# A change to a kernel

A Trainium2 kernel in Tile. Each change is traced through the code before it is run; then its result is given, and at the end why.

## The inputs

From the reference program:

~~~python
kernel_name = 'mk_gnn_resnorm_d4_gnn_r16_f1b5cd'
~~~

The reference program's inputs, by name, type and shape:

~~~text
x: float32 [6250, 160]
src: int32 [100000]
dst: int32 [100000]
edge_attr_16: float32 [100000, 16]
edge_attr_3: float32 [100000, 3]
edge_attr_4: float32 [100000, 4]
edge_attr_64: float32 [100000, 64]
node_vec1: float32 [6250, 1]
L0_gnn_gamma_s: float32 [64]
L0_gnn_beta_s: float32 [64]
L0_gnn_gamma_v: float32 [32]
L0_gnn_Ws_src: float32 [64, 64]
L0_gnn_Wv_src: float32 [32, 32]
L0_gnn_Ws_dst: float32 [64, 64]
L0_gnn_Wv_dst: float32 [32, 32]
L0_gnn_W_rbf: float32 [16, 224]
L0_gnn_W_alpha: float32 [96, 64]
L0_gnn_alpha_dot: float32 [1, 4, 16]
L0_gnn_Ws_val: float32 [96, 64]
L0_gnn_Wv_val: float32 [128, 32]
L0_gnn_Wg: float32 [64, 32]
L0_gnn_w2_ss: float32 [64]
L0_gnn_w2_sv: float32 [64]
L0_gnn_w2_vs: float32 [32]
L0_gnn_w2_vv0: float32 [32]
L0_gnn_w2_vv1: float32 [32]
L0_gnn_Ws_vlin: float32 [96, 64]
L0_gnn_Wv_vlin: float32 [128, 32]
L0_gnn_Wps: float32 [64, 64]
L0_gnn_Wpv: float32 [32, 32]
L1_gnn_W_skip0: float32 [64, 96]
L1_gnn_W_skip1: float32 [32, 32]
L1_gnn_W_nl0: float32 [64, 64]
L1_gnn_W_nl1: float32 [32, 32]
L1_gnn_W_fc1: float32 [64, 64]
L1_gnn_W_fc2: float32 [64, 224]
L1_gnn_W_out_s: float32 [96, 96]
L1_gnn_W_out_v: float32 [128, 32]
L2_gnn_Wfc1: float32 [16, 64]
L2_gnn_Wfc2: float32 [64, 192]
L2_gnn_Wsc0: float32 [64, 64]
L2_gnn_Wsc1: float32 [32, 32]
L2_gnn_Wl1_0: float32 [64, 64]
L2_gnn_Wl1_1: float32 [32, 32]
L2_gnn_Wl2_s: float32 [96, 64]
L2_gnn_Wl2_v: float32 [96, 32]
L2_gnn_Wa: float32 [96, 1]
L3_gnn_lin1_ws: float32 [64, 64]
L3_gnn_lin1_wv: float32 [32, 32]
L3_gnn_fc_w1: float32 [64, 64]
L3_gnn_fc_w2: float32 [64, 224]
L3_gnn_sc_ws: float32 [64, 96]
L3_gnn_sc_wv: float32 [32, 32]
L3_gnn_lin2_ws: float32 [96, 96]
L3_gnn_lin2_wv: float32 [128, 32]
~~~

## The kernel

This version passes the check below. Parts that the changes do not touch are left out, as marked.

~~~python
import math
from contextlib import ExitStack
import concourse.bass as bass
import concourse.tile as tile
from concourse import mybir
from concourse._compat import with_exitstack
from concourse.bass import ds
from concourse.masks import make_identity
F32 = mybir.dt.float32
I32 = mybir.dt.int32
AF = mybir.ActivationFunctionType
ALU = mybir.AluOpType
AX = mybir.AxisListType
PSUM = bass.MemoryType.PSUM
DRAM = bass.MemoryType.DRAM
P = 128
CH = 56
JB = 7
NJ = 4
S, V = 64, 32
# ... lines 21 to 23 left out
GR = 8
WN = 64
WC = 3
WM = 32
# ... lines 28 to 40 left out
def kernel_body(ctx: ExitStack, tc: tile.TileContext, t: dict, out: bass.AP):
    nc = tc.nc
    vec, act, pe, pool = nc.vector, nc.scalar, nc.tensor, nc.gpsimd
# ... lines 44 to 49 left out
    class Grid:
        def __init__(self, n, cut=None):
            self.n, self.cut = n, cut or self
            self.blocks = [(sum(n[:b]), m) for b, m in enumerate(n)]
            self.place = [(b, j) for b, m in enumerate(n) for j in range(m)]
        def parts(self, b):
            j0, m = self.blocks[b]
            return [(j - j0, k, slice(j * P, (j + k) * P)) for j, k in self.cut.blocks if j0 <= j < j0 + m]
# ... lines 58 to 67 left out
    NCH = NIT * CH
# ... lines 69 to 71 left out
    NW0 = -(-NCH // WC)
    NBLK0 = NP // WM
    def late_at(b):
        j0, m = blocks[b]
        c = NCH if b == len(blocks) - 1 else min(NCH, -(-(j0 + m) * P * NCH // NP) + 2 * WC)
        return (c - 1) // (2 * WC) + LAG
    def ahead():
# ... lines 79 to 95 left out
        for b, (j0, m) in enumerate(lead.blocks):
# ... lines 97 to 101 left out
            for k, x in enumerate(("root", "invert", "scale", "save")):
# ... lines 103 to 113 left out
    before = const.tile([P, P], F32, name="before")
# ... lines 115 to 180 left out
    with tc.tile_pool(name="prep", bufs=1) as prep:
# ... lines 182 to 215 left out
        with tc.tile_pool(name="prep_ps", bufs=2, space=PSUM) as ps, tc.tile_pool(name="prep_sb", bufs=3) as sb:
            for c in range(0, NCH, P):
# ... lines 218 to 221 left out
                act.copy(yt[0:m, :], pt[0:m, :])
# ... lines 223 to 235 left out
    with tc.tile_pool(name="win", bufs=1) as sb, tc.tile_pool(name="winp", bufs=1, space=PSUM) as ps:
# ... lines 237 to 247 left out
        one = sb.tile([1, P], F32, name="one")
        vec.memset(one, 1.0)
        def first_nodes(o, b0, bad, n):
            fb = sb.tile([1, NCH], F32, name="fb")[:, 0:n]
            vec.tensor_scalar(fb, b0, -1.0, float(NP), ALU.mult, ALU.add)
            vec.tensor_mul(fb, fb, bad)
            vec.tensor_add(o, fb, b0)
# ... lines 255 to 265 left out
        pe.matmul(pb, one, fb2, start=True, stop=True)
# ... lines 267 to 269 left out
        for h in range(2):
            q = slice(h * WN, (h + 1) * WN)
# ... lines 272 to 294 left out
        def highest(b0, n, K):
            hi = [sb.tile([1, NCH], F32, name=f"hi{i}")[:, 0:n] for i in range(2)]
            vec.memset(hi[0][:, 0:K], -FAR)
            vec.tensor_copy(hi[0][:, K:], b0[:, 0 : n - K])
            step, i = K, 0
            while step < n:
                vec.tensor_copy(hi[1 - i][:, 0:step], hi[i][:, 0:step])
                vec.tensor_tensor(hi[1 - i][:, step:], hi[i][:, step:], hi[i][:, 0 : n - step], ALU.max)
                step, i = step * 2, 1 - i
# ... lines 304 to 323 left out
        b0 = bad[:, 0, 0:NW0]
        vec.tensor_copy(d, di.rearrange("p a c -> p (a c)"))
        vec.tensor_copy(b0, d[0:1, 0:NCH:WC])
        hi = highest(b0, NW0, tab_n[2])
        vec.tensor_sub(bad[:, 1, 0:NW0], b0, hi)
        vec.tensor_scalar(bad[:, 1, 0:NW0], bad[:, 1, 0:NW0], float(WM), None, ALU.is_lt)
        pw = spread(bad, NW0)
        for h in range(4):
            pool.iota(li[h * WM : (h + 1) * WM, :], pattern=[[0, 1]], base=0, channel_multiplier=1)
        vec.tensor_copy(lane0, li)
        first_nodes(win0B, b0, bad[:, 1, 0:NW0], NW0)
        bd = sb.tile([P, NCH], F32, name="bd")
        vec.tensor_copy(bd[:, 0:NW0], pw[:, 1, 0:NW0])
        nb = sb.tile([P, NCH], F32, name="nb")
        for q in range(WC):
            m = -(-(NCH - q) // WC)
            dq = d[:, q:NCH:WC]
            bq, sq = nb[:, 0:m], r[:, 0:m]
            vec.tensor_sub(bq, dq, pw[:, 0, 0:m])
            vec.tensor_scalar(sq, bq, 0.0, None, ALU.is_lt)
            vec.tensor_scalar(bq, bq, float(WM), None, ALU.is_ge)
            vec.tensor_add(bq, bq, sq)
            vec.tensor_tensor(a[:, q:NCH:WC], bq, bd[:, 0:m], ALU.max)
        early = sb.tile([P, 1], F32, name="early")
        for b, (j0, m) in enumerate(blocks):
            c = min(NCH, (late_at(b) - LAG + 1) * 2 * WC)
            nxt = min(NCH, (late_at(b + 1) - LAG + 1) * 2 * WC) if b + 1 < len(blocks) else NCH
            if c < nxt:
                pool.memset(nb[:, c:nxt], float((j0 + m) * P))
        pool.memset(nb[:, 0 : min(NCH, (late_at(0) - LAG + 1) * 2 * WC)], 0.0)
        vec.tensor_tensor(r, d, nb, ALU.is_lt)
# ... lines 355 to 359 left out
        b0 = bad[:, 0, :]
        d = sb.tile([P, NCH], F32, name="d")
        vec.tensor_copy(d, di.rearrange("p a c -> p (a c)"))
        vec.tensor_copy(b0, d[0:1, :])
        hi = highest(b0, NCH, tab_n[0])
        vec.tensor_sub(bad[:, 1, :], b0, hi)
        vec.tensor_scalar(bad[:, 1, :], bad[:, 1, :], float(WM0), None, ALU.is_lt)
        pw = spread(bad, NCH)
        first_nodes(win0A, b0, bad[:, 1, :], NCH)
# ... lines 369 to 382 left out
        nb = sb.tile([P, NCH], F32, name="nb")
        vec.tensor_scalar(nb, pw[:, 0, 0:NCH], bf[:, 0:1], None, ALU.add)
        far = sb.tile([P, NCH], F32, name="far")
        vec.tensor_scalar(far, bd, -FAR, None, ALU.mult)
        vec.tensor_add(nb, nb, far)
        for g in range(4):
            q = slice(32 * g, 32 * g + 32)
            vec.tensor_copy(win0F[q, :], nb[q, g // 2 : NCH : 2])
        nb = sb.tile([P, NCH], F32, name="nb")
        vec.tensor_sub(nb, d, pw[:, 0, 0:NCH])
        vec.tensor_scalar(r, nb, 0.0, None, ALU.is_lt)
        vec.tensor_scalar(nb, nb, float(WM0), None, ALU.is_ge)
        vec.tensor_add(nb, nb, r)
        vec.tensor_tensor(a, nb, bd, ALU.max)
# ... lines 397 to 423 left out
        def __init__(self, ps, shared=0, name="nodes", grid=None):
# ... lines 425 to 431 left out
    def turned(sb, ps, x, name):
# ... lines 433 to 436 left out
        act.copy(xt, pt)
        return xt
    class Post:
# ... lines 440 to 444 left out
        def load(self, b):
            x = self.at["x", b] = self.sb.tile([P, NJ, F], F32, name="x", bufs=3 if self.lean else 5)
            for at, k_, q_ in self.grid.parts(b):
# ... lines 448 to 467 left out
        def save(self, b):
            for at, k_, q_ in self.grid.parts(b):
# ... lines 470 to 474 left out
    class Sums(Post):
# ... lines 476 to 478 left out
        def load(self, b):
            super().load(b)
            l, (j0, m) = self.l, self.grid.blocks[b]
            for k in range(tab_n[l]):
                for q, x in enumerate(tabs[l][k]):
                    n, w = x.shape[0], x.shape[2]
                    o = self.sb.tile([P, n, NJ * w], F32, name=f"tb{q}", bufs=2 if self.lean else {1: 9, 2: 6, 3: 6}[l])
                    for at, k_, q_ in self.grid.parts(b):
# ... lines 487 to 491 left out
            for at, k_, q_ in self.grid.parts(b):
                nc.sync.dma_start(sk[:, at : at + k_, :], by_part(skip[l][q_, :]))
            self.at["sk", b] = sk
        def begin(self, i):
# ... lines 496 to 504 left out
            for at, i, m in {2: [(288, slice(0, 1), 161), (0, slice(1, 4), 96)], 3: [(0, slice(0, 4), 160)]}[l]:
# ... lines 506 to 509 left out
        def turn(self, i):
# ... lines 511 to 521 left out
            for k0 in range(0, n, 4):
# ... lines 523 to 525 left out
                for k, (lo, m, *_) in enumerate(part):
                    m = P if k < full else m
                    pe.transpose(pt[0:m, k, :], xs[:, lo : lo + m], ident)
                act.copy(xt[:, k0 : k0 + full, :], pt[:, 0:full, :])
                if full < len(part):
                    m = part[-1][1]
                    act.copy(xt[0:m, k0 + full, :], pt[0:m, full, :])
        def out(self, i):
# ... lines 534 to 539 left out
            for k, (lo, m, m_w, at, first, last) in enumerate(self.w):
# ... lines 541 to 571 left out
    class Heads(Post):
        def __init__(self, sb, ps, w):
            super().__init__(sb, ps, w, 0)
        def load(self, b):
            j0, m = self.grid.blocks[b]
            q = slice(j0 * P, (j0 + m) * P)
# ... lines 578 to 619 left out
        def out(self, i):
# ... lines 621 to 630 left out
            act.copy(self.y(b)[:, j, :], po[:, 0:F])
# ... lines 632 to 680 left out
    class Pre0:
# ... lines 682 to 687 left out
        def out(self, i):
# ... lines 689 to 696 left out
            act.copy(self.at["f", b][:, :, j, :], po)
        def store(self, b):
            j0, m = self.grid.blocks[b]
            f = self.at.pop(("f", b))
            for k in range(2):
                for at, k_, q_ in self.grid.parts(b):
                    nc.sync.dma_start(by_part(feat[k][q_, :]), f[:, k, at : at + k_, :])
    class Pre:
# ... lines 705 to 710 left out
        def out(self, i):
# ... lines 712 to 729 left out
            for o, p_ in pairs:
                if l == 1:
                    act.copy(o, p_)
                else:
                    act.activation(o, p_, AF.Copy, scale=A[:, i : i + 1])
        def store(self, b):
            l, (j0, m) = self.l, self.grid.blocks[b]
            f, k = self.at.pop(("f", b))
            for at, k_, q_ in self.grid.parts(b):
# ... lines 739 to 749 left out
    def node_phase(post, pre):
# ... lines 751 to 753 left out
        with tc.manual_schedule():
            for b in range(2):
                post.load(b)
            for i in range(J + D + 2):
# ... lines 758 to 769 left out
                for b, (j0, m) in enumerate(grid.blocks):
# ... lines 771 to 775 left out
    class Woven:
        def __init__(self, post, pre):
            self.ops = {}
            for b, (j0, m) in enumerate(blocks):
# ... lines 780 to 783 left out
                for j in range(m):
                    for k, f in enumerate((post.begin, post.turn, post.out)):
# ... lines 786 to 790 left out
                for j in range(m):
                    for k, f in enumerate((pre.turn, pre.out)):
# ... lines 793 to 797 left out
        def step(self, s):
# ... lines 799 to 806 left out
            tp[:, :, 0:P].rearrange("p g (k c) -> p g k c", k=2), bc(fs, 2, 2), w[:, :, 0:P].rearrange("p g (k c) -> p g k c", k=2)
        )
        yield vec.tensor_mul(vb[:, :, :, 0:V], fv, wv(128))
        d = sb.tile([P, G, 3, V], F32, name="u_d", bufs=1)
        yield vec.tensor_mul(d, fv, bc(sh[:, :, 0:3], 3, V))
        yield vec.tensor_add(d[:, :, 0, :], d[:, :, 0, :], d[:, :, 1, :])
        yield vec.tensor_mul(
            tp[:, :, 320:384].rearrange("p g (i c) -> p g i c", i=2), d[:, :, 0:3:2, :], bc(w[:, :, 160:192], 2, 2)
        )
        q = sb.tile([P, G, 3, V], F32, name="u_q", bufs=1)
        yield vec.tensor_mul(q, fv, wv(192))
        e = sb.tile([P, G, 3, V], F32, name="u_e", bufs=1)
        yield vec.tensor_mul(d[:, :, 0:2, :], q[:, :, 1:3, :], bc(sh[:, :, 2:4], 3, V))
        vec.tensor_mul(d[:, :, 2, :], q[:, :, 0, :], bc(sh[:, :, 1], 2, V))
        yield vec.tensor_mul(e[:, :, 0, :], q[:, :, 2, :], bc(sh[:, :, 1], 2, V))
        yield vec.tensor_mul(e[:, :, 1:3, :], q[:, :, 0:2, :], bc(sh[:, :, 2:4], 3, V))
        yield vec.tensor_sub(vb[:, :, :, V : 2 * V], d, e)
    def gather(o, table, idx):
        pool.indirect_dma_start(
            out=o,
            out_offset=None,
            in_=table,
            in_offset=bass.IndirectOffsetOnAxis(ap=idx, axis=0),
        )
    def scatter_rows4(sb_, tables, first, x, op):
        at = 0
        for tab in tables:
            for i in range(tab.shape[0]):
                idx = first
                if i:
                    idx = sb_.tile([WM, 1], I32, name="idx")
                    vec.tensor_scalar(idx, first, i * NROWS, None, ALU.add)
                pool.indirect_dma_start(
                    out=tab.rearrange("i n w -> (i n) w"),
                    out_offset=bass.IndirectOffsetOnAxis(ap=idx, axis=0),
                    in_=x[at : at + WM, 0 : tab.shape[2]],
                    in_offset=None,
                    compute_op=op,
                )
                at += WM
    class Pair23:
        BLOCKS = {
            2: (10, [[(5, 1, 5)], [(0, 1, 3)], [(1, 1, 3)], [(1, 1, 2), (4, 1, 1)]]),
            3: (13, [[(8, 1, 5)], [(2, 1, 5)], [(0, 1, 5)], [(1, 1, 3), (5, 2, 2)]]),
        }
        def __init__(self, l, w, sb, ps, ns, gi, rel, y, e_at, rows, prs, os):
            self.l, self.w, self.sb, self.ps, self.ns = l, w, sb, ps, ns
            self.gi, self.rel, self.y, self.e_at, self.rows, self.prs, self.os = gi, rel, y, e_at, rows, prs, os
            self.n = sum(ns)
            self.mate, self.paired = None, False
            self.halves = [h for h in range(2) if ns[h]]
        def edges(self):
            nin, m = self.w["nin"], WC * P
            if self.mate:
                self.e = self.mate.e2[:, 1]
                return
            e = self.e2 = self.sb.tile([2 * nin, 2, m], F32, name="e", bufs=3)
            self.e = e[:, 0]
            for h in self.halves:
                q = slice(h * nin, (h + 1) * nin)
                if self.paired:
                    x = self.e_at(0, 4 * WC).rearrange("i (s h c) -> i s h c", s=2, h=2)
                    nc.sync.dma_start(e[q], x[:, :, h, :])
                else:
                    nc.sync.dma_start(e[q, 0, 0 : self.ns[h] * P], self.e_at(h * WC, self.ns[h]))
        def bases(self):
            _, self.base = nc.values_load_multi_w_load_instructions(
                self.rows, engines=(mybir.EngineType.SP,), min_val=0, max_val=NP
            )
        def load(self):
            self.f = self.sb.tile([P, 2 * WC, F], F32, name="f", bufs=3)
            for c in range(self.n):
                yield gather(self.f[:, c, :], feat[self.l + 1][:, :], self.gi[:, c : c + 1])
        def hidden(self):
            w, m = self.w, self.ns[0] * P
            ph = self.ps.tile([P, 512], F32, name="ph", bufs=1)
            lo = self.ns[1] * P
            for q, k in ((slice(0, lo), 2 * w["nin"]), (slice(lo, m), w["nin"])):
                if q.start < q.stop:
                    pe.matmul(ph[:, q], w["w1"][0:k, :], self.e[0:k, q], start=True, stop=True)
# ... lines 887 to 901 stand in the diff
            oy4 = oy.rearrange("p c (i m) -> p c i m", i=4)[:, 0:n]
            eq = (bc(self.rel, 2, WM), bc(iota_n[:, 0:WM], 1, n), ALU.is_equal)
            if self.l == 2:
                vec.tensor_tensor(oy4[:, :, 0, :], *eq)
                vec.tensor_mul(oy4[:, :, 1:4, :], bc(oy4[:, :, 0, :], 2, 3), bc(self.y[:, :, 1:4], 3, WM))
            else:
                on = self.sb.tile([P, 2 * WC, WM], F32, name="on", bufs=2)
                vec.tensor_tensor(on[:, 0:n], *eq)
                vec.tensor_mul(oy4, bc(on[:, 0:n], 2, 4), bc(self.y, 3, WM))
        def products(self):
            l, n = self.l, self.n
            self.pr = next(self.prs)
            pr = self.pr[:, 0:n]
            f, ww = self.f[:, 0:n], self.ww[:, 0:n]
            fs, fv = f[:, :, 0:S], f[:, :, S:F].rearrange("p g (i c) -> p g i c", i=3)
            lo = 8 if l == 3 else 5
            pb = pr[:, :, 0 : (lo + 5) * V].rearrange("p g (b c) -> p g b c", c=V)
            wy = ww
            if l == 2:
                wy = self.sb.tile([P, 2 * WC, 96], F32, name="wy", bufs=1)[:, 0:n]
                vec.tensor_mul(wy, ww[:, :, 0:96], bc(self.y[:, :, 0], 2, 96))
            def pairs(b0, b1, y, w):
                vec.tensor_mul(pb[:, :, b0 : b1 + 1 : b1 - b0, :], fv[:, :, 0:3:2, :], bc(w, 2, 2))
                vec.tensor_mul(pb[:, :, y, :], fv[:, :, 1, :], w)
            if l == 3:
                vec.tensor_mul(pr[:, :, 2 * V : 4 * V], fs, ww[:, :, 96:160])
                pairs(6, 7, 0, ww[:, :, 160:192])
                pairs(1, 4, 5, ww[:, :, 192:224])
            else:
                vec.tensor_mul(pr[:, :, V : 3 * V], fs, ww[:, :, 96:160])
                pairs(0, 4, 3, ww[:, :, 160:192])
            vec.tensor_mul(pr[:, :, lo * V : (lo + 2) * V], fs, wy[:, :, 0:S])
# ... lines 934 to 957 stand in the diff
        def add_to(self, h):
            scatter_rows4(self.sb, tabs[self.l][h], self.rows[h], self.o[h], ALU.add)
    def edge_loop23(l, w, res, nodes):
        ft = {2: "es16T", 3: "ef64T"}[l]
        def rotating(sb, k):
            nb = Pair23.BLOCKS[l][0]
            ts = [sb.tile([P, 2 * WC, nb * V + (l == 2)], F32, name=f"pr{i}") for i in range(k)]
            if l == 2:
                for x in ts:
                    vec.memset(x[:, :, nb * V : nb * V + 1], 1.0)
            while True:
                yield from ts
        def rows_of(sb, k):
            ts = [sb.tile([P, 161 if l == 2 else 160], F32, name=f"o{i}") for i in range(k)]
            if l == 2:
                for x in ts:
                    vec.memset(x, 0.0)
            while True:
                yield from ts
        with ExitStack() as c0:
            sb = c0.enter_context(tc.tile_pool(name=f"sb{l}", bufs=1))
            ps = c0.enter_context(tc.tile_pool(name=f"ps{l}", bufs=1, space=PSUM))
            nsb = c0.enter_context(tc.tile_pool(name=f"nodes_in{l}", bufs=2))
            woven = Woven(*nodes(nsb, Banks(ps, 2)))
            prs = rotating(sb, 3)
            os = rows_of(sb, 8)
            xs = []
            NPAIR = -(-NW0 // 2)
            with tc.manual_schedule():
                for s in range(max(NPAIR + LAG, woven.n)):
                    if s < NPAIR:
                        c0 = s * 2 * WC
                        ns = [max(0, min(WC, NCH - c0 - h * WC)) for h in range(2)]
                        q = slice(c0, c0 + sum(ns))
                        def e_at(c, n, c0=c0):
                            return t[ft][:, (c0 + c) * P : (c0 + c + n) * P]
                        rows = win0B[:, 2 * s : 2 * s + 2]
                        x = Pair23(l, w, sb, ps, ns, res["src"][:, q], res["rel"][:, q], res["y"][:, q, 0:4], e_at, rows, prs, os)
                        if s % 2 and xs[s - 1].paired:
                            x.mate = xs[s - 1]
                        x.paired = c0 + 4 * WC <= NCH
                        xs.append(x)
                    x0, x1, x2, x3, _, x5, x6 = (xs[s - k] if 0 <= s - k < NPAIR else None for k in range(7))
                    load = x1.load() if x1 else iter(())
                    if x6:
                        x6.bases()
                        x6.write(0)
                    if x0:
                        x0.edges()
                    for _ in range(3):
                        next(load, None)
                    if x5:
                        x5.sums(0)
                    if x2:
                        x2.hidden()
                    if x5 and 1 in x5.halves:
                        x5.sums(1)
                    if x3:
                        x3.places()
                        x3.weights()
                        x3.products()
                    if x6 and 1 in x6.halves:
                        x6.write(1)
                    for _ in load:
                        pass
                    woven.step(s)
        with ExitStack() as c1:
            n = nc.values_load(todo0[0:1, 0:1], min_val=0, max_val=NIT)
            it = c1.enter_context(tc.For_i(0, n, 1))
            c2 = c1.enter_context(ExitStack())
            io = c2.enter_context(tc.tile_pool(name=f"late{l}", bufs=1))
            rows = ds(it * P, P)
            far = io.tile([P, CH], F32, name="far")
            nc.sync.dma_start(far, late0e[rows, :])
            si = io.tile([P, CH], I32, name="si")
            nc.sync.dma_start(si, t["src_col"][rows, :])
            y = io.tile([P, CH, 4], F32, name="y")
            nc.sync.dma_start(y, t["ea5"][rows, :].rearrange("p (c i) -> p c i", i=5)[:, :, 0:4])
            at = io.tile([P, 1], F32, name="at")
            vec.tensor_copy(at, lane0)
# ... lines 1038 to 1045 left out
            ri = sb.tile([WM, 1], I32, name="ri")
            vec.tensor_copy(ri, at[0:WM, :])
            vec.tensor_scalar(at, at, float(WM), None, ALU.add)
            for c0 in range(0, CH, 2 * WC):
                ns = [max(0, min(WC, CH - c0 - h * WC)) for h in range(2)]
                q = slice(c0, c0 + sum(ns))
                def e_at(c, n, c0=c0):
                    return t[ft][:, ds(it * (CH * P) + (c0 + c) * P, n * P)]
                x = Pair23(l, w, sb, ps, ns, si[:, q], rel[:, q], y[:, q, :], e_at, [ri, ri], prs, os)
# ... lines 1055 to 1069 left out
    class Group1:
# ... lines 1071 to 1075 left out
        def load(self):
# ... lines 1077 to 1081 left out
            if self.rel is None:
                self.dn = sb.tile([P, H * P], I32, name="dn", bufs=2)
                for h in range(2):
                    q = slice(h * WN, (h + 1) * WN)
# ... lines 1086 to 1099 left out
        def masks(self):
            sb, H = self.sb, GR // 2
            self.same = sb.tile([P, GR, P], F32, name="same", bufs=5)
# ... lines 1103 to 1106 left out
            else:
                on = sb.tile([P, H, 2, WN], F32, name="on", bufs=1)
# ... lines 1109 to 1115 left out
                act.copy(self.ot, pt)
            m = sb.tile([P, GR, P], F32, name="earlier", bufs=1)
# ... lines 1118 to 1120 left out
            r = sb.tile([P, GR], F32, name="row", bufs=1)
# ... lines 1122 to 1124 left out
        def hidden(self):
            ph = self.ps.tile([P, 512], F32, name="ph", bufs=1)
            pe.matmul(ph, self.w["w1"], self.e, start=True, stop=True)
            self.hid = self.sb.tile([P, 512], F32, name="hid", bufs=2)
            act.activation(self.hid, ph, AF.Relu)
        def features(self, c):
            if c == 0:
                self.fw = self.sb.tile([P, GR, F + 224], F32, name="fw", bufs=2)
            H, w2 = GR // 2, self.w["w2"]
            pf = [self.ps.tile([P, 512], F32, name="pf", bufs=2)[:, 0 : F + 224] for h in range(2)]
            for h in range(2):
                q = slice(h * S, (h + 1) * S)
                pe.matmul(pf[h][:, F:], self.hid[q, c * P : (c + 1) * P], w2[q, :], start=True, stop=True)
            for h in range(2):
                q = slice(h * WN, (h + 1) * WN)
                pe.matmul(pf[h][:, 0:F], self.ot[q, c * P : (c + 1) * P], self.xw[q, :], start=True, stop=True)
            for h in range(2):
                act.copy(self.fw[:, h * H + c, :], pf[h])
# ... lines 1143 to 1145 left out
        def turn(self, c):
# ... lines 1147 to 1150 left out
            act.copy(self.xts[c], pt)
# ... lines 1152 to 1159 left out
        def directed(self, p):
# ... lines 1161 to 1163 left out
            act.copy(lv[:, 0], z[:, :, 96:192])
            vec.tensor_mul(t_, bc(z[:, :, 192:224], 2, 3), bc(self.sh[:, 2 * p : 2 * p + 2, 0:3], 3, V))
            vec.tensor_add(lv[:, 1], t_.rearrange("p c i v -> p c (i v)"), z[:, :, 0:96])
        def sums(self, p):
# ... lines 1168 to 1173 left out
            act.copy(o, po[:, :, 0:192])
# ... lines 1175 to 1183 left out
    def edge_loop1(w, res, nodes):
        H = GR // 2
        tables = [x[0][0] for x in tabs[1]]
        with ExitStack() as c0:
# ... lines 1188 to 1208 left out
            with tc.manual_schedule():
                for u in range(min(AHEAD), 0):
                    ahead(u)
                for st in range(NG + 5):
                    if st < NG:
                        g = st
                        s = slice(g * GR, (g + 1) * GR)
# ... lines 1216 to 1262 left out
        with ExitStack() as c2:
# ... lines 1264 to 1277 left out
            at = io.tile([P, 1], F32, name="at")
# ... lines 1279 to 1289 left out
            for g in range(CH // GR):
                s = slice(g * GR, (g + 1) * GR)
# ... lines 1292 to 1310 left out
    class Window0:
        def __init__(self, w, sb, ps, n, k, radial, dst, gi, y, yc, ids, node_idx, rows, tps):
# ... lines 1313 to 1317 left out
            self.t, self.z, self.pa = {}, {}, {}
            self.f = self.xt = self.th = self.q = self.val = self.a = self.pz = self.po = None
            self.groups = [(g, c) for g, c in enumerate(ORDER0) if c < n]
# ... lines 1321 to 1332 left out
            self.on = self.sb.tile([P, 2, P], F32, name="on", bufs=3)
# ... lines 1334 to 1339 left out
        def ends(self):
            self.wf = self.ps.tile([P, WC0, 512], F32, name="wf", bufs=1)
            for g, c in self.groups:
                q = slice(32 * g, 32 * g + WM0)
                pe.matmul(self.wf[:, c, 0:F], self.on[q, c // 2, :], self.fw[q, :], start=True, stop=True)
        def weights(self):
            for g, c in self.groups:
                q = slice(32 * g, 32 * g + 32)
# ... lines 1348 to 1354 left out
        def product1(self, piece):
# ... lines 1356 to 1359 left out
            if piece == 0:
                vec.tensor_mul(o[:, :, 0:2, 0:S], bc(f[:, :, 0:S], 2, 2), w[:, :, 0:128].rearrange("p c (b k) -> p c b k", k=S))
            elif piece == 1:
                vec.tensor_mul(o[:, :, :, 96:P], fv, bc(w[:, :, 128:160], 2, 3))
            elif piece == 2:
# ... lines 1365 to 1381 left out
        def turned(self, c):
            if self.xt is None:
                self.xt = self.sb.tile([P, 3, WC0, P], F32, name="xt", bufs=2)
            act.copy(self.xt[:, :, c, :], self.t[c][:, 0 : 3 * P].rearrange("p (k e) -> p k e", k=3))
# ... lines 1386 to 1429 left out
        def channels(self):
            n, e = self.n, self.np * P
            self.cp = pt = self.bank()[:, 0:e]
            for h in range(2):
                q = slice(h * S, (h + 1) * S)
# ... lines 1435 to 1447 left out
            row = self.row = sb.tile([P, 2, HW], F32, name="row", bufs=6)
# ... lines 1449 to 1477 left out
            self.py = self.sb.tile([P, WC0, 4, S], F32, name="py", bufs=2)
            p = self.pe[:, 0 : n * S].rearrange("p (c m) -> p c m", m=S)
            vec.tensor_mul(self.py[:, 0:n], bc(p, 2, 4), bc(self.y, 3, S))
        def sums(self, p):
            self.pa[p] = pa = self.bank()
            for h in range(2):
                c = 2 * p + h
                py = self.py[:, c].rearrange("p i m -> p (i m)")
                pe.matmul(pa[:, h * 256 : (h + 1) * 256], self.val[:, c, 0:P], py, start=True, stop=True)
        def summed(self, p):
            if self.a is None:
                self.a = self.sb.tile([P, 2, 2, 8, 32], F32, name="a", bufs=2)
            act.copy(self.a[:, p], self.pa[p].rearrange("p (h k m) -> p h k m", h=2, k=8))
# ... lines 1491 to 1498 left out
        def summed_z(self):
# ... lines 1500 to 1502 left out
            act.copy(self.az[:, :, 0 : 2 * m], z)
# ... lines 1504 to 1539 left out
    class Radial:
        def __init__(self, sb, yb, parts, m):
            self.sb, self.yb, self.parts, self.m = sb, yb, parts, m
            self.yr = None
        def load(self, k):
            m = self.m
            if k not in self.parts:
# ... lines 1547 to 1550 left out
            e, y = self.parts[k]
# ... lines 1552 to 1554 left out
        def turn(self):
            m, yr, yb = self.m, self.yr, self.y
            for q in [slice(0, P)] if len(self.parts) == 4 else [slice(32 * g, 32 * g + 32) for g in self.parts]:
# ... lines 1558 to 1580 left out
    def edge_loop0(w, res):
        with tc.tile_pool(name="sb0", bufs=1) as sb, tc.tile_pool(name="ps0", bufs=1, space=PSUM) as ps:
# ... lines 1583 to 1614 left out
            def group(s):
# ... lines 1616 to 1619 left out
                return (
                    Radial(sb, yb, {g: (e[:, c::WC0, :], y[:, c::WC0, :]) for g, c in enumerate(ORDER0)}, m),
# ... lines 1622 to 1624 left out
            with tc.manual_schedule():
                for s in range(NST + max(x[0] for x in STEP0)):
                    if s < NST:
                        c0 = s * WC0
                        q = slice(c0, c0 + WC0)
# ... lines 1630 to 1644 left out
        with ExitStack() as c2:
# ... lines 1646 to 1669 left out
            tps, yb = rotating(sb, 1), with_ones(sb, 1, 1)
            flat = tabs[0][0][0].rearrange("i n w -> (i n) w")
            for c in range(CH):
                e = t["es16T"][:, ds(it * (CH * P) + c * P, P)].rearrange("i (c p) -> i c p", p=P)
                yrow = y_rows[ds(it * CH + c, 1), :].rearrange("(o c) p -> o c p", o=1)
                radial = Radial(sb, yb, {g: (e, yrow) for g, k in enumerate(ORDER0) if k < 2}, 1)
                dst = late0[ds(it * CH + c, 1), :].rearrange("(o c) p -> o c p", o=1)
                x = Window0(
                    w, sb, ps, 2, 0, radial, Ends(sb, [dst, dst], 1), [si[:, c : c + 1]] * 2, y[:, c, :, 0:4],
                    y[:, c, :, 1:6], ids, gi, None, tps,
                )
                old = sb.tile([P, HW], F32, name="old")
                gather(old, flat, gh)
                for name in (
                    "edges 0", "edges 1", "nodes", "radial_load", "radial_turn", "ends_load", "masks", "others", "ends",
                    "weights", "features", "dots", "dot 1", "dot 2", "product1 0", "product1 1", "product1 2", "product1 3",
                    "turn 0", "turned 0", "linear 0", "tanh 0", "directed 0", "turn 1", "turned 1", "linear 1", "tanh 1",
                    "directed 1", "crossed", "joined 0", "joined 1", "gates", "values", "gated", "channels", "leak", "leaky",
                    "scores", "largest", "negated", "exps", "denominators", "by_edge", "weighted", "sums 0", "summed 0",
                    "sums_z 0", "summed_z", "outputs 0", "even", "odd",
                ):
                    name, *arg = name.split()
                    arg = [old] if name in ("largest", "exps", "odd") else [int(k) for k in arg]
                    getattr(x, name)(*arg)
                pool.indirect_dma_start(
                    out=flat,
                    out_offset=bass.IndirectOffsetOnAxis(ap=gh, axis=0),
                    in_=x.row[:, 0, :],
                    in_offset=None,
                    compute_op=ALU.bypass,
                )
    def resident(wp):
        si = wp.tile([P, NIT, CH], I32, name="r_src")
        nc.sync.dma_start(si, t["src_col"].rearrange("(a p) c -> p a c", p=P))
        sf = wp.tile([P, NCH], F32, name="r_srcf")
        vec.tensor_copy(sf, si.rearrange("p a c -> p (a c)"))
        di = wp.tile([P, NIT, CH], I32, name="r_dst")
        nc.sync.dma_start(di, t["dst_col"].rearrange("(a p) c -> p a c", p=P))
        rel = wp.tile([P, NCH], F32, name="r_rel")
        vec.tensor_copy(rel, di.rearrange("p a c -> p (a c)"))
        fi = wp.tile([1, NW0], F32, name="r_first")
        vec.tensor_copy(fi, rel[0:1, 0:NCH:WC])
        one = wp.tile([1, P], F32, name="r_one")
        vec.memset(one, 1.0)
        with tc.tile_pool(name="r_ps", bufs=1, space=PSUM) as ps:
            pb = ps.tile([P, NW0], F32, name="r_pb")
            pe.matmul(pb, one, fi, start=True, stop=True)
            for q in range(WC):
                r = rel[:, q:NCH:WC]
                vec.tensor_sub(r, r, pb[:, 0 : r.shape[-1]])
        y = wp.tile([P, NCH, 4], F32, name="r_y")
        with tc.tile_pool(name="r_sb", bufs=1) as sb:
            y5 = sb.tile([P, NIT, CH * 5], F32, name="r_y5")
            nc.sync.dma_start(y5, t["ea5"].rearrange("(a p) m -> p a m", p=P))
            act.copy(y, y5.rearrange("p a (c i) -> p (a c) i", i=5)[:, :, 0:4])
            nc.sync.dma_start(y_l1.rearrange("(a p) m -> p a m", p=P), y.rearrange("p (a c) i -> p a (c i)", a=NIT))
        return {
            "src": si.rearrange("p a c -> p (a c)"),
            "srcf": sf,
            "rel": rel,
            "y": y,
        }
    res = resident(ctx.enter_context(tc.tile_pool(name="resident", bufs=1)))
    def edge_weights(wp, l):
        n = f"L{l}_gnn_"
        w1, w2 = {1: ("W_fc1", "W_fc2"), 2: ("Wfc1", "Wfc2"), 3: ("fc_w1", "fc_w2")}[l]
        nin, wn = (16, 192) if l == 2 else (64, 224)
        a = wp.tile([2 * nin, P], F32, name="w1")
        vec.memset(a, 0.0)
        b = wp.tile([P, wn], F32, name="w2")
        for h in range(2):
            q = slice(h * S, (h + 1) * S)
            nc.sync.dma_start(a[h * nin : (h + 1) * nin, q], t[n + w1])
            if l == 1:
                nc.sync.dma_start(b[q, :], t[n + w2])
            else:
                for to, lo, m in ((0, 0, S), (S, 128, V), (96, S, S), (160, 160, wn - 160)):
                    nc.sync.dma_start(b[q, to : to + m], t[n + w2][:, lo : lo + m])
        if l != 1:
            vec.tensor_scalar(b, b, 0.125, None, ALU.mult)
# ... lines 1750 to 1763 stand in the diff
                ("l1", P, [(0, 0, ws[0:S, :]), (S, 96, wv[0:S, :])]),
                ("l2", S, [(0, 0, wv[S:P, :]), (S, V, wv[S:P, :])]),
                ("l3", 160, [(0, 0, wv[S:P, :]), (S, V, ws[S:96, :]), (96, V, ws[S:96, :])]),
            ):
                w[k] = wp.tile([P, m], F32, name=k)
                vec.memset(w[k], 0.0)
                for row, at, x in parts:
                    nc.sync.dma_start(w[k][row : row + x.shape[0], at : at + x.shape[1]], x)
                vec.tensor_scalar(w[k], w[k], 1.0 / 32.0, None, ALU.mult)
        return w
    def out_weights(wp, l):
        n = f"L{l}_gnn_"
        if l == 2:
            ws, wv, cols, vat, r = t[n + "Wl2_s"], t[n + "Wl2_v"], F + 1, S, 1.0 / math.sqrt(96.0)
        else:
            ws, wv, cols, vat, r = t[n + "lin2_ws"], t[n + "lin2_wv"], 192, 96, None
        rows = 448 if l == 2 else 640
        nk = -(-rows // P)
        big = wp.tile([P, nk, cols], F32, name="big")
        vec.memset(big, 0.0)
        def put(row, src, lo, scale=None):
            m, c = src.shape
            while m:
                k, p = row // P, row % P
                q = min(m, P - p)
                at = big[p : p + q, k, lo : lo + c]
                nc.sync.dma_start(at, src[0:q, :])
                if scale is not None:
                    vec.tensor_scalar(at, at, scale, None, ALU.mult)
                src, row, m = src[q:, :], row + q, m - q
        def scalars(row, a, b):
            put(row, ws[a:b, :], 0)
            if l == 2:
                put(row, t[n + "Wa"][a:b, :], F)
        def vectors(row, a, b, i, sign=1.0):
            put(row, wv[a:b, :], vat + i * V, None if sign == 1.0 else sign)
        lo = 288 if l == 2 else 0
        scalars(lo, 0, S)
        for i in range(3):
            vectors(lo + S + i * V, S, 96, i)
        if l == 2:
            for i, (s_, d_) in enumerate(((32, 0), (96, 160), (192, 256))):
                vectors(s_, 0, S, i)
                scalars(d_, S, 96)
            vec.tensor_scalar(big, big, r, None, ALU.mult)
        else:
            for i, (s_, d_, c_) in enumerate(
                ((160, 288, {1: 256, 2: 224}), (384, 320, {0: 352, 2: 448}), (512, 608, {0: 480, 1: 576}))
            ):
                vectors(s_, 0, S, i)
                scalars(d_, S, 96)
                for j, at in c_.items():
                    vectors(at, 96, P, 3 - i - j, -1.0 if (j - i) % 3 == 1 else 1.0)
            vec.tensor_scalar(big[:, :, 0:96], big[:, :, 0:96], 0.25 / math.sqrt(96.0), None, ALU.mult)
            vec.tensor_scalar(big[:, :, 96:192], big[:, :, 96:192], 0.25 / math.sqrt(128.0), None, ALU.mult)
        return [(k * P, min(P, rows - k * P), big[0 : min(P, rows - k * P), k, :], 0, k == 0, k == nk - 1) for k in range(nk)]
    def node_weights(wp, l, tag=""):
        s8, s32 = 0.125, 1.0 / math.sqrt(32.0)
        fs, fv, ks, kv, a, b = {
            1: ("L1_gnn_W_nl0", "L1_gnn_W_nl1", "L1_gnn_W_skip0", "L1_gnn_W_skip1", 1.0, 1.0),
            2: ("L2_gnn_Wl1_0", "L2_gnn_Wl1_1", "L2_gnn_Wsc0", "L2_gnn_Wsc1", s8, s32),
            3: ("L3_gnn_lin1_ws", "L3_gnn_lin1_wv", "L3_gnn_sc_ws", "L3_gnn_sc_wv", s8, s32),
        }[l]
        ss = skip_w[l] - 3 * V
        s_ = wp.tile([P, ss + S], F32, name="w_s" + tag)
        vec.memset(s_, 0.0)
        nc.sync.dma_start(s_[0:S, 0:ss], t[ks])
        nc.sync.dma_start(s_[0:S, ss:], t[fs])
        v_ = wp.tile([P, 6 * V], F32, name="w_v" + tag)
        vec.memset(v_, 0.0)
        for h, x in enumerate((fv, kv)):
            for i in range(3):
                q = slice((i + 1) * V, (i + 2) * V)
                nc.sync.dma_start(v_[q, h * 3 * V + i * V : h * 3 * V + (i + 1) * V], t[x])
        if l != 1:
            vec.tensor_scalar(s_, s_, a, None, ALU.mult)
            vec.tensor_scalar(v_, v_, b, None, ALU.mult)
        return {"s": s_, "v": v_}
    def weights1(wp):
        pv = wp.tile([P, 3 * V], F32, name="wpv")
# ... lines 1844 to 1858 left out
    wp1 = c1.enter_context(tc.tile_pool(name="w1", bufs=1))
    with ExitStack() as c0:
        wp = c0.enter_context(tc.tile_pool(name="w0", bufs=1))
        with tc.tile_pool(name="nodes0", bufs=2) as sb, tc.tile_pool(name="nodes0p", bufs=2, space=PSUM) as ps:
# ... lines 1863 to 1888 left out
            for k in range(3):
                q = slice(k * V, (k + 1) * V)
# ... lines 1891 to 1898 left out
            act.copy(wvt, pt[0:S, 0, 0:96])
            po = ps.get("pf", 2)[:, 0 : 2 * F].rearrange("p (k f) -> p k f", k=2)
            pe.matmul(po[0:96, 0, 0:V], wvt, wg, start=True, stop=True)
            act.copy(m[0:96, S:96], po[0:96, 0, 0:V])
# ... lines 1903 to 1925 left out
            for h in range(2):
                q = slice(h * S, (h + 1) * S)
# ... lines 1928 to 1952 left out
            q = slice(0, S)
# ... lines 1954 to 1959 left out
            for j in range(2):
                q = slice(S + j * V, S + (j + 1) * V)
# ... lines 1962 to 1965 left out
            for i, (k, src, kind, scale) in vectors(2).items():
                q = slice(i * V, (i + 1) * V)
# ... lines 1968 to 1972 left out
            act.copy(yc[:, :, 0:3], res["y"][:, :, 1:4])
            act.copy(yc[:, :, 3:5], res["y"][:, :, 1:3])
# ... lines 1975 to 1978 left out
        w1 = weights1(wp1)
        edge_loop0(we, res)
    edge_loop1(w1["e"], res, lambda sb, ps: (post := Heads(sb, ps, w1), Pre(sb, ps, 1, w1["n"], post)))
    c1.close()
    with tc.tile_pool(name="w2", bufs=1) as wp:
# ... lines 1984 to 1989 left out
        wo, wn = out_weights(wp, 2), node_weights(wp, 3, "n")
        edge_loop23(2, we, res, lambda sb, ps: (post := Sums(sb, ps, wo, 2), Pre(sb, ps, 3, wn, post)))
    with tc.tile_pool(name="w3", bufs=1) as wp:
# ... lines 1993 to 2048 left out
~~~

## The check

Each version is built for the chip and then run in the instruction-level simulator with its race detector on. The run must end, and the outputs must be finite and agree with the reference within bounds. A version can fail by a data race, a semaphore race, a deadlock, NaN or inf, wrong values, a read of memory that it has not written, or a refusal by the build. The simulator fills memory that was never written with NaN and refuses most reads of bytes that still belong to an earlier tile. Tile gives a tile its slot at its first write; tiles of one tag take their slots in the order in which the code first writes them, while other ready work may be reordered; a deadlock over slots is found when the kernel is built.

## Change 1, to the kernel above

~~~diff
--- before.py
+++ after.py
@@ -887,15 +887,16 @@
             self.hid = self.sb.tile([P, WC * P], F32, name="hid", bufs=2)
             act.activation(self.hid[:, 0:m], ph[:, 0:m], AF.Silu, scale=w["hs"])
         def weights(self):
-            w, w_z = self.w["w2"], self.w["w2z"]
+            w = self.w["w2"]
             wn = w.shape[-1]
             self.ww = self.ps.tile([P, 2 * WC, 256], F32, name="ww", bufs=1)
-            for q in (0, WC + 1, 1, WC + 2, 2, WC):
-                h, c = q // WC, q % WC
-                if c < self.ns[h]:
-                    k = slice(0, P) if q in (2, WC) else slice(h * S, (h + 1) * S)
-                    m = w_z[:, h, :] if q in (2, WC) else w[k, :]
-                    pe.matmul(self.ww[:, q, 0:wn], self.hid[k, c * P : (c + 1) * P], m, start=True, stop=True)
+            for c in range(WC):
+                for h in range(2):
+                    if c < self.ns[h]:
+                        k = slice(h * S, (h + 1) * S)
+                        pe.matmul(
+                            self.ww[:, h * WC + c, 0:wn], self.hid[k, c * P : (c + 1) * P], w[k, :], start=True, stop=True
+                        )
         def places(self):
             n = self.n
             self.oy = oy = self.sb.tile([P, 2 * WC, P], F32, name="oy", bufs=3)
@@ -934,24 +935,31 @@
             vec.tensor_mul(pb[:, :, lo + 2 : lo + 5, :], fv, bc(wy[:, :, S:96], 2, 3))
         def sums(self, h):
             nb, parts = self.BLOCKS[self.l]
-            m = nb * V + (self.l == 2)
             pa = self.ps.tile([P, 512], F32, name="pa", bufs=2)
             for c in range(self.ns[h]):
                 q = h * WC + c
-                pe.matmul(pa[:, 0:m], self.oy[:, q, :], self.pr[:, q, 0:m], start=c == 0, stop=c == self.ns[h] - 1)
+                at = [0] * 4
+                for piece in range(2):
+                    for i, ps_ in enumerate(parts):
+                        if piece < len(ps_):
+                            r = slice(i * WM, (i + 1) * WM)
+                            b0, step, k = ps_[piece]
+                            e = k * V + (self.l == 2 and i == 0)
+                            o, x = pa[r, at[i] : at[i] + e], self.pr[:, q, b0 * V : b0 * V + e]
+                            if step > 1:
+                                x = self.pr[:, q, 0 : nb * V].rearrange("p (b c) -> p b c", c=V)
+                                x = x[:, b0 : b0 + (k - 1) * step + 1 : step, :]
+                                o = o.rearrange("p (b c) -> p b c", c=V)
+                            pe.matmul(o, self.oy[:, q, r], x, start=c == 0, stop=c == self.ns[h] - 1)
+                            at[i] += e
             if h == 0:
                 self.o = [None] * 2
             o = self.o[h] = next(self.os)
-            for i, ps_ in enumerate(parts):
-                q, at = slice(i * WM, (i + 1) * WM), 0
-                for b0, step, k in ps_:
-                    e = k * V + (self.l == 2 and i == 0)
-                    if step == 1:
-                        act.copy(o[q, at : at + e], pa[q, b0 * V : b0 * V + e])
-                    else:
-                        x = pa[q, 0 : nb * V].rearrange("p (b c) -> p b c", c=V)
-                        act.copy(o[q, at : at + e].rearrange("p (b c) -> p b c", c=V), x[:, b0 : b0 + (k - 1) * step + 1 : step, :])
-                    at += k * V
+            if self.l == 3:
+                act.copy(o, pa[:, 0:160])
+            else:
+                act.copy(o[:, 0:96], pa[:, 0:96])
+                act.copy(o[0:WM, 96:161], pa[0:WM, 96:161])
         def write(self, h):
             tab = tabs[self.l][h][0]
             nc.sync.dma_start(tab[:, ds(self.base[h], WM), :], self.o[h])
@@ -1750,14 +1758,7 @@
         vec.tensor_scalar(b[:, 160:192], b[:, 160:192], R3, None, ALU.mult)
         if l != 2:
             vec.tensor_scalar(b[:, 192:224], b[:, 192:224], R2, None, ALU.mult)
-        bz = None
-        if l != 1:
-            bz = wp.tile([P, 2, wn], F32, name="w2z")
-            vec.memset(bz, 0.0)
-            for h in range(2):
-                q = slice(h * S, (h + 1) * S)
-                vec.tensor_copy(bz[q, h, :], b[q, :])
-        w = {"w1": a, "w2": b, "w2z": bz, "nin": nin, "hs": {1: 1.0, 2: 0.25, 3: 0.125}[l]}
+        w = {"w1": a, "w2": b, "nin": nin, "hs": {1: 1.0, 2: 0.25, 3: 0.125}[l]}
         if l == 1:
             ws, wv = t[n + "W_out_s"], t[n + "W_out_v"]
             for k, m, parts in (
~~~

### Trace

1. The diff, hunk by hunk.
- Hunk 1, `weights`: drops `w_z`. All six matmuls into PSUM tile `ww` [128, 6, 256] fp32 now take `k = slice(h * S, (h + 1) * S)` with `w[k, :]`. The slot order goes from 0, 4, 1, 5, 2, 3 to 0, 3, 1, 4, 2, 5.
- Hunk 2, `sums`: one matmul per chunk into `pa[:, 0:m]` becomes five, each into `pa[r, at[i] : at[i] + e]` on 32 partitions, with `start=c == 0`. The copies `pa` to `o` become one (l=3) or two (l=2). Tag `pa` keeps `bufs=2`.
- Hunk 3, `edge_weights`: removes tile `w2z`, its memset, two copies and the dictionary key.

2. Hunk 1, banks. One slot of `ww` is 256 × 4 = 1024 bytes and a bank is 2048 bytes. Slots 0 and 1 lie in the tile's first bank, 2 and 3 in the second, 4 and 5 in the third. With `WC = 3`, h=0 owns slots 0 to 2 and h=1 owns slots 3 to 5, so the second bank holds one slot of each half.

3. Hunk 1, row tiles. The operands `self.hid[k, ...]` and `w[k, :]` start at partition 0 for h=0 and at 64 for h=1, 64 rows each. First pair, `ns = [3, 3]`:
- c=0, h=0: slot 0, bank 0, rows 0-63
- c=0, h=1: slot 3, bank 1, rows 64-127
- c=1, h=0: slot 1, bank 0, rows 0-63
- c=1, h=1: slot 4, bank 2, rows 64-127
- c=2, h=0: slot 2, bank 1, rows 0-63
- c=2, h=1: slot 5, bank 2, rows 64-127

A middle pair repeats this. The last pair may have shorter `ns`; `NIT` is left out. Every output covers 128 partitions, hence all four quadrants.

4. Do two row tiles write one bank with no wait between them? Bank 1 receives slot 3 from rows 64-127 and slot 2 from rows 0-63. The old line `k = slice(0, P) if q in (2, WC)` ran exactly these two slots over all 128 rows, with the zero-padded `w_z` cancelling the other half, so each bank had one row tile. The Trainium skill, "PSUM — Partial Sum Buffer", states that different row tiles may not access one bank at the same time, that software has to synchronise them, and that two such writes raise the collision error even at disjoint columns. Between the second and fifth matmul stand only two more matmuls, which read the same `hid` and `w` and write other slots of `ww`. The byte ranges of slots 2 and 3 are disjoint, so no data dependence joins them; the TensorE queue order is all that remains.

5. Does queue order close it? The Trainium skill, "TensorE: Matmul & The Clock Gate", states that matmuls start and end in program order and that matmuls on different row groups run concurrently. Program order of starts and ends does not say that the fifth starts after the second has ended. The third matmul uses rows 0-63 and ends after the second, which may keep the two apart in time on the chip, but the Trainium skill does not say that this counts as synchronisation. No semaphore lies between the two writes to bank 1. This is an unordered pair on every full pair of chunks, first at s=3, where `x3 = xs[0]` calls `x3.weights()`.

6. Hunk 1, values. `hid[k, c*P:(c+1)*P]` against `w[k, :]` contracts 64 rows, the sum that the padded form gave. Each matmul has `start=True, stop=True` and nothing accumulates, so clearing a bank's bits leaves the neighbour slot's data intact. `wn` is 192 or 224, below 256. The arithmetic is unchanged.

7. Hunk 2, shapes and bounds. For l=2, `pr` is 10 × 32 + 1 = 321 wide.
- i=0: (5,1,5), e = 161, reads `pr` 160:321, writes `pa[0:32, 0:161]`
- i=1: (0,1,3), reads 0:96, writes `pa[32:64, 0:96]`
- i=2: (1,1,3), reads 32:128, writes `pa[64:96, 0:96]`
- i=3: (1,1,2) writes `pa[96:128, 0:64]`, then (4,1,1) reads 128:160 and writes 64:96

For l=3, `pr` is 416 wide: i=0 reads 256:416, i=1 reads 64:224, i=2 reads 0:160, each writing 160 columns. For i=3, piece 0 writes 0:96 and piece 1 reads blocks 5 and 7 into 96:160. The stationary operand `oy[:, q, r]` is [128, 32], the outputs start at partitions 0, 32, 64, 96, and all use the full 128 rows, so these are column tiles of one row tile. All indices are in range.

8. Hunk 2, reads of `pa`. For l=2, `pa[:, 0:96]` is written on all four quadrants and `pa[0:WM, 96:161]` by i=0. For l=3, `pa[:, 0:160]` is written in full. In `o` for l=2, rows 32-127 at columns 96:161 hold the zeros of `vec.memset(x, 0.0)` in `rows_of`. Both copies run on ScalarE after the matmuls they depend on; no unwritten byte is read.

9. Hunk 2, accumulation. Does one group's start disturb another? Quadrants 0 to 2 hold one group each. Quadrant 3 holds two, and both carry `start=c == 0`. By the Trainium skill, "PSUM — Partial Sum Buffer", a starting matmul clears the written-bits of the whole bank on the quadrants it writes. For l=2, h=0, `ns[0] = 3`:
- c=0, piece 0: clears quadrant 3, writes chunk 0 to columns 0:64, sets those bits
- c=0, piece 1: clears quadrant 3 again, including 0:64, writes 64:96
- c=1, piece 0: no start, bits clear, overwrites 0:64 with chunk 1
- c=2, piece 0: bits set, adds chunk 2

Columns 0:64 of partitions 96-127 end as chunk 1 plus chunk 2; chunk 0 is lost. For l=3 the same holds for columns 0:96. The simulator follows these bits, so the sums are finite and wrong on every schedule. This first occurs at s=5, in `x5.sums(0)`, and shows at the comparison after the run.

10. Hunk 3. The only printed reader of `"w2z"` was `weights`, now rewritten. The removed copies carried an order from `b` to `bz` only; the matmuls read `b` directly and depend on its last `tensor_scalar`. SBUF use shrinks and no PSUM tile changes size.

11. Weighing. Two faults stand. The lost first chunk in quadrant 3 of `pa` is certain but surfaces only as wrong values once the run ends. The two row tiles writing bank 1 of `ww` without a semaphore come earlier, at s=3 of the layer-2 edge loop against s=5, and recur on each full pair; a race detector that treats PSUM by bank and row tile stops there. If it accepts queue order for that pair, the run ends with wrong values instead. The forecast is a PSUM bank conflict in `weights`, with wrong values from `sums` second.

Verdict before the run: it fails with a data race (chance of passing: 3 in 100).

### Result

The version failed with a data race.

~~~text
PsumBankConflict: PSUM bank conflict (core 0): PE WRITE(ww_86031) and the earlier PE WRITE(ww_86031) both use PSUM bank 2, partitions 0-31, and nothing orders them: the earlier instruction is PE instruction #27128 and engine PE is only synchronized with PE instructions through #27125. PSUM collision: two Tensor Engine matmuls from different row tiles (stationary operands at SBUF partitions 64 and 0, tiling mode 64x128) write the same PSUM bank quadrant (partitions 0-127 and 0-127) without ordering. The PE array runs different row tiles of one tiling mode concurrently; on trn2 this is NRT error 1004 (PSUM_COLLISION) at 4 or more fp32 columns per matmul and silently wrong sums at 1-2 columns.
Prior Instruction I-86033 :  PE Matmult out=[dt.float32@ww_86031_set+768:[[1536, 128], [1, 192]]] in=[dt.float32@w2_84792_set+12288:[[192, 64], [1, 192]], dt.float32@hid_86003_set+24576:[[384, 64], [1, 128]]] start_tensor_calc=True stop_tensor_calc=True tile_size=(64, 128) tile_position=(64, 0) 
Current Instruction I-86036 :  PE Matmult out=[dt.float32@ww_86031_set+512:[[1536, 128], [1, 192]]] in=[dt.float32@w2_84792_set:[[192, 64], [1, 192]], dt.float32@hid_86003_set+256:[[384, 64], [1, 128]]] start_tensor_calc=True stop_tensor_calc=True tile_size=(64, 128) tile_position=(0, 0) 
~~~

## Trying a fix

Step 4 found it: current +512 is slot 2 (position 0), earlier +768 slot 3 (position 64); bank 2 is `ww`'s middle bank. Both need 128 rows over zero padding; likely no spare bank. Step 9's lost chunk needs one `start` in quadrant 3.

~~~diff
--- before.py
+++ after.py
@@ -888,5 +888,5 @@
             act.activation(self.hid[:, 0:m], ph[:, 0:m], AF.Silu, scale=w["hs"])
         def weights(self):
-            w = self.w["w2"]
+            w, w_z = self.w["w2"], self.w["w2z"]
             wn = w.shape[-1]
             self.ww = self.ps.tile([P, 2 * WC, 256], F32, name="ww", bufs=1)
@@ -894,8 +894,8 @@
                 for h in range(2):
                     if c < self.ns[h]:
-                        k = slice(h * S, (h + 1) * S)
-                        pe.matmul(
-                            self.ww[:, h * WC + c, 0:wn], self.hid[k, c * P : (c + 1) * P], w[k, :], start=True, stop=True
-                        )
+                        q = h * WC + c
+                        k = slice(0, P) if q in (2, WC) else slice(h * S, (h + 1) * S)
+                        m = w_z[:, h, :] if q in (2, WC) else w[k, :]
+                        pe.matmul(self.ww[:, q, 0:wn], self.hid[k, c * P : (c + 1) * P], m, start=True, stop=True)
         def places(self):
             n = self.n
@@ -951,5 +951,6 @@
                                 x = x[:, b0 : b0 + (k - 1) * step + 1 : step, :]
                                 o = o.rearrange("p (b c) -> p b c", c=V)
-                            pe.matmul(o, self.oy[:, q, r], x, start=c == 0, stop=c == self.ns[h] - 1)
+                            first = c == 0 and piece == 0
+                            pe.matmul(o, self.oy[:, q, r], x, start=first, stop=c == self.ns[h] - 1)
                             at[i] += e
             if h == 0:
@@ -1759,5 +1760,12 @@
         if l != 2:
             vec.tensor_scalar(b[:, 192:224], b[:, 192:224], R2, None, ALU.mult)
-        w = {"w1": a, "w2": b, "nin": nin, "hs": {1: 1.0, 2: 0.25, 3: 0.125}[l]}
+        bz = None
+        if l != 1:
+            bz = wp.tile([P, 2, wn], F32, name="w2z")
+            vec.memset(bz, 0.0)
+            for h in range(2):
+                q = slice(h * S, (h + 1) * S)
+                vec.tensor_copy(bz[q, h, :], b[q, :])
+        w = {"w1": a, "w2": b, "w2z": bz, "nin": nin, "hs": {1: 1.0, 2: 0.25, 3: 0.125}[l]}
         if l == 1:
             ws, wv = t[n + "W_out_s"], t[n + "W_out_v"]
~~~

Slots 2 and 3 again share one full-height row tile, and the other banks hold one half each. In quadrant 3 piece 0 clears the bits once; piece 1 finds its columns clear, overwrites, then adds. `w2z` takes the SBUF it took before and PSUM stays equal. The remaining risks are the new column-tiled matmuls and piece 1 opening without `start`, which relies on queue order after piece 0. Both look sound, so a pass is likely. Chance of passing: 86 in 100.

The patched version stopped with an error in the simulator.

~~~text
RuntimeError: I-86132: start=False matmul into pa_86117 outside an open accumulation group in that PSUM bank (none started, already stopped, or the data belongs to another group): missing start=True?
~~~

### A second try, on top of the first

The bank conflict is gone; the first patch fell short in `sums`, where it joined quadrant 3's pieces under one `start` but left both with a `stop`. The message names a `start=False` matmul into `pa_86117` and offers "already stopped". Numbered one by one from 86118, as the `ww` matmuls were from 86032, a chunk takes five numbers, so I-86132 is likely the fifteenth: c=2, piece 1. Just before it c=2, piece 0, i=3 ran with `stop=c == self.ns[h] - 1` true and closed the group. Piece 1 at c=0 and c=1 had run inside the open group. The repair must stop each quadrant's group only on its last piece of the last chunk. A second `start` in between would clear piece 0's bits again.

~~~diff
--- before.py
+++ after.py
@@ -952,5 +952,6 @@
                                 o = o.rearrange("p (b c) -> p b c", c=V)
                             first = c == 0 and piece == 0
-                            pe.matmul(o, self.oy[:, q, r], x, start=first, stop=c == self.ns[h] - 1)
+                            last = c == self.ns[h] - 1 and piece == len(ps_) - 1
+                            pe.matmul(o, self.oy[:, q, r], x, start=first, stop=last)
                             at[i] += e
             if h == 0:
~~~

For i=3 the group opens at c=0, piece 0 and closes at the last chunk's piece 1; with one chunk it still opens and closes once. The other quadrants have one piece and keep their flags. The numbering suggests that the simulator keeps groups by quadrant and took piece 1's earlier writes. No space or tile changes. What remains is a stricter group check or a fault later in the run, such as layer 3's strided piece; a pass is likely. Chance of passing: 90 in 100.

The patched version passed the check.

The run confirms the two patches together; neither the `start` nor the new order was tested alone, and the patched version was not run on a chip. By the PSUM page the flag for the last matmul of a group has no observable effect on hardware, so the second patch changes no result on a chip and only meets the simulator's check of groups; the first patch removed the two faults that a chip could meet. Together they cure both faults but give up part of the change: `w2z` and the 128-row matmuls for slots 2 and 3 return. "Both need 128 rows" is too strong: separate banks per half would also do, given room; "likely no spare bank" guesses at left-out lines. "must stop" also overstates: each piece's chunks could form a group of their own.

## Why change 1 failed

The first rule: two matmuls from different row tiles may not write one PSUM bank quadrant without synchronisation. The message states it, for row tiles of one tiling mode. The passing kernel was protected because it ran the two slots of the shared bank over `slice(0, P)` with the zero-padded `w_z`, so no bank had two row tiles.

A chip is exposed too: these 192-column writes give error 1004 if they overlap; whether they do, with two matmuls between them, is not run.

The second rule, from the Trainium skill, "PSUM — Partial Sum Buffer": a starting matmul clears the written-bits of its whole bank on the quadrants it writes, so pieces that share a quadrant and interleave their chunks take one start between them. Here the simulator's check of groups adds that a matmul without start has to fall inside an open group, so the stop belongs to the last matmul of them all. Before the change one matmul per chunk covered all columns of `pa`, with one start and one stop.

The trace in hindsight. Steps 3 to 5 decided it: they placed slots 3 and 2 in one bank, from rows 64-127 and 0-63, as the second and fifth matmul, the pair that the message names. Step 4 cites the disjoint-column case, which the page gives for pairs of different engines; here the message shows the conflict between two row tiles at disjoint slots. The first result settles the doubt of steps 5 and 11: the checker does not accept queue order for this pair. Whether the third matmul separates them in time on a chip stays open. Step 9's lost first chunk follows from the PSUM page, but no run showed it: the failing version stopped earlier, and the patched version passed with one start for quadrant 3. Step 9 looked at the starts only; the stops mattered to the simulator once the pieces shared a group. Steps 9 and 11 also took it as certain that this fault would let the run end and show only as wrong values. The second message shows that the simulator checks groups as well as written-bits, so the changed kernel could have been stopped in `sums` by that check. No run tried this. Step 3 left the last pair open because `NIT` is left out; step 10 rested on printed readers of `"w2z"` only.

To carry over. When a change puts matmuls on different row tiles, map each output to its 2 KiB PSUM bank and its quadrants, and check that no bank quadrant is written from two row tiles of one tiling mode without a wait or an explicit drain. Where it splits one accumulation into pieces that share a bank quadrant and interleave their chunks, check that the pieces start once, at the first matmul of them all, and, for the simulator's check of groups, stop once, at the last.
